# A change to a kernel

A Trainium2 kernel in raw Bass. Each change is traced through the code before it is run; then its result is given, and at the end why.

## The inputs

From the reference program:

~~~python
kernel_name = 'mk_hybrid_d1_jaxref_r8_c68f3c'
~~~

The reference program's inputs, by name, type and shape:

~~~text
L0_attn_a_x: float32 [4, 512, 128]
L0_attn_a_norm_w: float32 [2, 128]
L0_attn_a_in_proj_w: float32 [2, 512, 128]
L0_attn_a_conv_w: float32 [2, 256, 4]
L0_attn_a_conv_b: float32 [2, 256]
L0_attn_a_x_proj_w: float32 [2, 40, 256]
L0_attn_a_dt_w: float32 [2, 256, 8]
L0_attn_a_dt_b: float32 [2, 256]
L0_attn_a_A_log: float32 [2, 256, 16]
L0_attn_a_Dp: float32 [2, 256]
L0_attn_a_out_w: float32 [2, 128, 256]
L0_attn_b_Wq: float32 [128, 64]
L0_attn_b_Wk: float32 [128, 64]
L0_attn_b_Wg1: float32 [128, 16]
L0_attn_b_Wg2: float32 [16, 64]
L0_attn_b_Wv: float32 [128, 128]
L0_attn_b_Wg: float32 [128, 128]
L0_attn_b_bg: float32 [128]
L0_attn_b_Wo: float32 [128, 128]
L0_ffn_gate_w: float32 [8, 128]
L0_ffn_w1: float32 [8, 128, 512]
L0_ffn_b1: float32 [8, 512]
L0_ffn_w2: float32 [8, 512, 128]
L0_ffn_b2: float32 [8, 128]
~~~

## The kernel

This version passes the check below. Parts that the changes do not touch are left out, as marked.

~~~python
from contextlib import ExitStack
import numpy as np
import concourse.bass as bass
from concourse import mybir
P = 128
D = 128
B, SEQ = 4, 512
TOK = B * SEQ
NCH = 4
CH = TOK // NCH
LAYERS = 2
HALVES = 2
NST = 16
DTR = 8
KCONV = 4
BETA = 0.6
QTOK = 1024
SPAN = 64
UNITS = TOK // SPAN
UPB = SEQ // SPAN
GRP = 4
EXP, DFF, CAP = 8, 512, 320
SLOTS = EXP * CAP
NBLK = TOK // P
ST = SLOTS // P
GS = 4
NT = 3
FJ = DFF // P
HEADS, DK, DV = 16, 4, 8
GT = HEADS * DK * DV // P
EPS = 1e-5
FAR = 4096.0
# ... lines 33 to 35 left out
ALU = mybir.AluOpType
ACT = mybir.ActivationFunctionType
AX = mybir.AxisListType
SM = {}
_at = 0
for _name, _n in (("conv_w", LAYERS * HALVES * KCONV), ("conv_b", LAYERS * HALVES), ("dt_b", LAYERS * HALVES),
                  ("dp", LAYERS * HALVES), ("norm_w", LAYERS), ("a_log", LAYERS * HALVES * NST),
                  ("b1", EXP * FJ), ("bg", 1), ("gate", EXP)):
    SM[_name] = _at
    _at += _n
SMALL = _at
C_ID, C_AVG, C_AVG8, C_TRI, C_ONE, C_RAMP, C_EBASE, C_MASK, C_IOTA, C_CENTRE = range(10)
NCONST = 10
XW = 3 * 2 * NST + DTR
GQ, GK, GV, GG, GO, GG1, GEND = 0, 512, 1024, 1536, 1664, 1792, 1808
NORMS = [(True, None), (False, 0), (False, 1), (True, None), (True, None)]
def pieces(e):
    a = e * CAP
    out = []
    while a < (e + 1) * CAP:
        n = min(P - a % P, (e + 1) * CAP - a)
        out.append((a // P, a % P, n, a - e * CAP))
        a += n
    return out
def centred_before(k):
    return sum(c for c, _ in NORMS[:k])
def build(nc, io):
    with ExitStack() as ctx:
        def sb(name, shape, dt=F32):
            return ctx.enter_context(nc.sbuf_tensor(name, shape, dt))
        sems = {}
        def sem(name):
            if name not in sems:
                sems[name] = ctx.enter_context(nc.semaphore(name))
            return sems[name]
        X = sb("X", [P, TOK])
        F = sb("F", [P, 8 * TOK])
        BIG = sb("BIG", [P, 12 * TOK])
        STK = sb("STK", [P, TOK], BF16)
        SEL = sb("SEL", [P, NST, P], BF16)
        AUX = sb("AUX", [P, TOK])
        WIN = sb("WIN", [P, LAYERS, 4 * P])
        XPW = sb("XPW", [P, LAYERS, HALVES, XW])
        DTW = sb("DTW", [P, LAYERS, HALVES * P])
        WOUT = sb("WOUT", [P, LAYERS, HALVES, P])
        SMT = sb("SMT", [P, SMALL])
        CST = sb("CST", [P, NCONST, P])
        NEGA = sb("NEGA", [P, LAYERS * HALVES, NST])
        RTS = sb("RTS", [P, 9, NBLK])
        IDX = sb("IDX", [P, ST], U32)
        A0 = sb("A0", [P, HALVES * NST * (UNITS + 1)])
        PS = ctx.enter_context(nc.psum_tensor("PS", [P, 8, CH], F32))
# ... lines 88 to 91 left out
        RT = AUX[:, 0:10 * P].rearrange("p (i d) -> p i d", d=P)
        def tile(k):
            return BIG[:, (4 + k) * TOK:(5 + k) * TOK]
        XN = tile(7)
        def small(name, k=0):
            return SMT[:, SM[name] + k:SM[name] + k + 1]
        def ch(ap, c):
            return ap[:, c * CH:(c + 1) * CH]
        def flat(ap):
            return ap.rearrange("p a b -> p (a b)")
# ... lines 102 to 105 left out
        Y = u
        def slot(par, k):
            return BIG[:, (9 * par + k) * 1024:(9 * par + k + 1) * 1024].rearrange("p (m t) -> p m t", m=HALVES)
        def xpad(par):
            return BIG[:, (9 * par + 7) * 1024:(9 * par + 7) * 1024 + HALVES * (SEQ + 3)].rearrange(
                "p (m t) -> p m t", m=HALVES)
        def split_rest(par):
            return slot(par, 6)[0:96, 0, :]
        def split_mid(par):
            return slot(par, 5)[0:96, 0, :].bitcast(BF16)[:, 0:CH]
        def b_rows(par):
            return slot(par, 5)[0:NST, 1, :]
        def rank(par):
            return slot(par, 6)[:, 1, :]
# ... lines 120 to 143 left out
        centred = tile(4)
        sq_moe = tile(5)
        B2R = STK[:, :].bitcast(F32).rearrange("p (e d) -> p e d", e=EXP)
        GC = F[:, 8192:8192 + 2 * GT * P + HEADS * DK]
        GW = F[:, 9472:9472 + GEND]
        RED = GC[:, 0:GT * P].rearrange("p (g m) -> p g m", g=GT)
        SPR = GC[:, GT * P:2 * GT * P].rearrange("p (g m) -> p g m", g=GT)
        WG2 = GC[:, 2 * GT * P:2 * GT * P + HEADS * DK]
        token_dram = [nc.dram_tensor(f"tokens{k}", (TOK, D), F32, kind="Internal").ap() for k in (0, 1)]
        result_dram = [nc.dram_tensor(f"results{k}", (TOK, D), F32, kind="Internal").ap() for k in (0, 1)]
        def norm_input(k, c):
            if k == 0:
                return [(sem("x_loaded"), 16)]
            if k == 1:
                return [(sem("norm_out"), c + 1)]
            if k == 2:
                return [(sem("outproj_added"), c + 1)]
            if k == 3:
                return [(sem("moe_added"), c + 1)]
            return [(sem("o_copied"), c // 2 + 1)]
        def norm_buffers(k):
            src = tile(6) if k == 4 else X[:, :]
            dst = X[:, :] if k == 0 else (tile(6) if k == 4 else XN[:, :])
            t = {1: 4, 2: 0}.get(k, 3)
            return src, dst, tile(t), tile(t + 1), tile(t + 2)
        def norm_pe(pe, k):
            src, _, _, sq, _ = norm_buffers(k)
            avg = CST[:, C_AVG8, :] if k == 4 else avg_all
            if NORMS[k][0]:
                for c in range(NCH):
                    for s, v in norm_input(k, c):
                        pe.wait_ge(s, v)
                    pe.matmul(PS[:, c, :], avg, ch(src, c), start=True, stop=True).then_inc(sem("mean_ps"), 1)
            for c in range(NCH):
                pe.wait_ge(sem("squared"), NCH * k + c + 1)
                pe.matmul(PS[:, 4 + c, :], avg, ch(sq, c), start=True, stop=True).then_inc(sem("var_ps"), 1)
        def norm_act(act, k):
            src, _, xc, sq, rs = norm_buffers(k)
            for c in range(NCH):
                if NORMS[k][0]:
                    act.wait_ge(sem("centred"), NCH * centred_before(k) + c + 1)
                    a = xc
                else:
                    for s, v in norm_input(k, c):
                        act.wait_ge(s, v)
                    a = src
                nc.scalar.activation(ch(sq, c), ch(a, c), ACT.Square).then_inc(sem("squared"), 1)
            for c in range(NCH):
                act.wait_ge(sem("var_ps"), NCH * k + c + 1)
                nc.scalar.activation(ch(rs, c), PS[:, 4 + c, :], ACT.Ln, bias=eps_col).then_inc(sem("log_var"), 1)
            for c in range(NCH):
                act.wait_ge(sem("log_var"), NCH * k + c + 1)
                nc.scalar.activation(ch(rs, c), ch(rs, c), ACT.Exp, scale=-0.5).then_inc(sem("rstd"), 1)
        def norm_dve(dve, k):
            src, dst, xc, _, rs = norm_buffers(k)
            centre, w = NORMS[k]
            if centre:
                for c in range(NCH):
                    dve.wait_ge(sem("mean_ps"), NCH * centred_before(k) + c + 1)
                    nc.vector.tensor_tensor(ch(xc, c), ch(src, c), PS[:, c, :], ALU.subtract).then_inc(sem("centred"), 1)
            for c in range(NCH):
                dve.wait_ge(sem("rstd"), NCH * k + c + 1)
                if centre:
                    dve.wait_ge(sem("centred"), NCH * centred_before(k) + c + 1)
                    nc.vector.tensor_tensor(ch(dst, c), ch(xc, c), ch(rs, c), ALU.mult).then_inc(sem("norm_out"), 1)
                else:
                    nc.vector.scalar_tensor_tensor(out=ch(dst, c), in0=ch(src, c), scalar=small("norm_w", w),
                                                   in1=ch(rs, c), op0=ALU.mult, op1=ALU.mult).then_inc(sem("norm_out"), 1)
        def rows_until(k, h):
            return NT * EXP * k + sum(1 for e in range(EXP) for tl, _, _, _ in pieces(e) if tl <= h)
        def norm_done(k, c=NCH - 1):
            return NCH * k + c + 1
        eps_tile = sb("EPSC", [P, 2])
        eps_col = eps_tile[:, 0:1]
        block = ctx.enter_context(nc.Block())
        @block.sync
        def _(sp):
            sp.dma_start(CST[:, :, :], io["consts"]).then_inc(sem("consts_loaded"), 16)
            sp.dma_start(X[:, :], io["x"]).then_inc(sem("x_loaded"), 16)
            sp.dma_start(SMT[:, :], io["small"]).then_inc(sem("small_loaded"), 16)
            sp.dma_start(WIN[:, :, :], io["w_in"]).then_inc(sem("mamba_loaded"), 16)
            sp.dma_start(XPW[:, :, :, :], io["w_x"]).then_inc(sem("mamba_loaded"), 16)
            sp.dma_start(DTW[96:96 + DTR + 1, :, :], io["w_dt"]).then_inc(sem("mamba_loaded"), 16)
            sp.dma_start(WOUT[:, :, :, :], io["w_out"]).then_inc(sem("mamba_loaded"), 16)
            sp.dma_start(F[0:96, 0:NST * P], io["sel"]).then_inc(sem("sel_loaded"), 16)
            sp.wait_ge(sem("zeros"), 1)
            for k in (0, 1):
                sp.dma_start(result_dram[k].rearrange("(p r) d -> p (r d)", p=P),
                             F[:, 6144:6144 + TOK]).then_inc(sem("results_zeroed"), 16)
            for L in range(LAYERS):
                sp.wait_ge(sem("z_ps"), HALVES * NCH * (L + 1))
                for k in (0, 1):
                    sp.dma_start(rbm[k][SPAN:P, :], io["momentum"]).then_inc(sem("momentum_rows"), 16)
            sp.wait_ge(sem("gated"), LAYERS * UNITS)
            sp.wait_ge(sem("state1"), LAYERS * UNITS)
            sp.dma_start(XN[:, :], io["x"]).then_inc(sem("x_again"), 16)
            sp.dma_start(W1[:, :, :], io["w1"]).then_inc(sem("experts_loaded"), 16)
            sp.dma_start(W2[:, :, :, :], io["w2"]).then_inc(sem("experts_loaded"), 16)
            sp.dma_start(flat(B2R), io["b2"]).then_inc(sem("b2_loaded"), 16)
            for k in (0, 1):
                for c in range(NCH):
                    sp.wait_ge(sem("token_rows"), NBLK * k + 4 * (c + 1))
                    sp.dma_start(token_dram[k][c * CH:(c + 1) * CH, :].rearrange("(j p) d -> p j d", p=P),
                                 xtok[:, 4 * c:4 * c + 4, :]).then_inc(sem("tokens_stored"), 16)
                sp.wait_ge(sem("scattered"), 16 * ST * (k + 1))
                for c in range(NCH):
                    sp.dma_start(fetched[:, 4 * c:4 * c + 4, :],
                                 result_dram[k][c * CH:(c + 1) * CH, :].rearrange("(j p) d -> p j d", p=P)
                                 ).then_inc(sem(f"fetched{c}"), 16)
                if k == 0:
                    sp.dma_start(GW, io["w_gla"]).then_inc(sem("gla_loaded"), 16)
                    sp.dma_start(GC, io["gla_consts"]).then_inc(sem("gla_loaded"), 16)
            for c in range(NCH):
                sp.wait_ge(sem("moe_added"), NCH + c + 1)
                sp.dma_start(io["out"][:, c * CH:(c + 1) * CH], ch(X[:, :], c)).then_inc(sem("out_stored"), 16)
            sp.wait_ge(sem("tokens_stored"), 16 * NCH * 2)
            sp.wait_ge(sem("results_zeroed"), 32)
            sp.wait_ge(sem("scattered"), 16 * ST * 2)
            sp.wait_ge(sem("out_stored"), 16 * NCH)
# ... lines 263 to 270 left out
                    pool.wait_ge(sem("norm_out"), norm_done(0))
# ... lines 272 to 283 left out
                def split(c):
                    q = NCH * L + c
                    pool.wait_ge(sem("split_rest"), q + 1)
                    rest, mid = split_rest(c % 2), split_mid(c % 2)
                    part = slice(c * CH, (c + 1) * CH)
                    nc.gpsimd.tensor_copy(mid, rest).then_inc(sem("split_mid"), 1)
                    pool.wait_ge(sem("split_mid"), q + 1)
                    nc.gpsimd.tensor_copy(STK[32:64, part], mid[32:64, :]).then_inc(sem("split_done"), 1)
                    pool.wait_ge(sem("split_done"), 2 * q + 1)
                    nc.gpsimd.tensor_tensor(STK[64:96, part], rest[64:96, :], mid[64:96, :], ALU.subtract).then_inc(sem("split_done"), 1)
                    pool.wait_ge(sem("split_done"), 2 * q + 2)
                def sp_rest(c):
                    part = slice(c * CH, (c + 1) * CH)
                    pool.wait_ge(sem("sp_low"), NCH * L + c + 1)
                    pool.wait_ge(sem("sp_max"), NCH * L + c + 1)
                    nc.gpsimd.tensor_tensor(above[:, :, part], above[:, :, part], delta[:, :, part], ALU.subtract).then_inc(sem("sp_rest"), 1)
# ... lines 300 to 306 left out
                def inputs_of(s, base):
                    if not (isinstance(base, int) and base + s < 2):
                        pool.wait_ge(sem("ut_ps"), U0 + base + s - 1)
                    at = (base + s) * SPAN
                    sl = slice(at, at + SPAN) if isinstance(at, int) else bass.ds(at, SPAN)
                    nc.gpsimd.tensor_tensor(us[s % 2], delta[:, :, sl], xs[:, :, sl], ALU.mult).then_inc(sem("us_ready"), 1)
                def rows_of_b(s, base):
                    if not (isinstance(base, int) and base + s < 2):
                        pool.wait_ge(sem("v1_ps"), U0 + base + s - 1)
                        pool.wait_ge(sem("ut_ps"), U0 + base + s)
                    row = bt[:, base + s, :] if isinstance(base, int) else bt[:, bass.ds(base + s, 1), :].rearrange("p a n -> p (a n)")
                    nc.gpsimd.tensor_tensor(rbm[s % 2][0:SPAN, :].rearrange("p (n t) -> p n t", n=NST),
                                            CST[0:SPAN, C_MASK, 0:SPAN].unsqueeze(1).to_broadcast([SPAN, NST, SPAN]),
                                            row.unsqueeze(2).to_broadcast([SPAN, NST, SPAN]),
                                            ALU.mult).then_inc(sem("rb_ready"), 1)
                def fold(s, base):
                    p = prod[s % 2]
                    pool.wait_ge(sem("readout"), U0 + base + s + 1)
                    for h in (8, 4):
                        nc.gpsimd.tensor_tensor(p[:, :, 0:h, :], p[:, :, 0:h, :], p[:, :, h:2 * h, :], ALU.add
                                                ).then_inc(sem("folded"), 1)
                        if h == 8:
                            pool.wait_ge(sem("folded"), 2 * (U0 + base + s) + 1)
                def pool_slot(s, base, more=True):
                    if more:
                        inputs_of(s + 2, base)
                        rows_of_b(s + 2, base)
                    if not (isinstance(base, int) and base + s == 0):
                        fold(s - 1, base)
# ... lines 336 to 372 left out
        def _(act):
            chain = [0]
            def link(ins):
                chain[0] += 1
                ins.then_inc(sem("act_chain"), 1)
                act.wait_ge(sem("act_chain"), chain[0])
# ... lines 379 to 383 left out
            for L in range(LAYERS):
# ... lines 385 to 389 left out
                def inner_out(c):
                    q = NCH * L + c
                    for m in range(HALVES):
                        act.wait_ge(sem("inner_ps"), HALVES * q + m + 1)
                        if c >= 2:
                            act.wait_ge(sem("conv_done"), q - 1)
                        nc.scalar.activation(xpad(c % 2)[:, m, KCONV - 1:], PS[:, m, :], ACT.Copy).then_inc(sem("xb_out"), 1)
                def gate_out(c):
                    for m in range(HALVES):
                        act.wait_ge(sem("z_ps"), HALVES * (NCH * L + c) + m + 1)
                        nc.scalar.activation(ch(zs[:, m, :], c), PS[:, HALVES + m, :], ACT.Silu).then_inc(sem("z_out"), 1)
                def conv_out(c):
                    act.wait_ge(sem("conv_done"), NCH * L + c + 1)
                    nc.scalar.activation(xs[:, :, c * CH:(c + 1) * CH], slot(c % 2, 0), ACT.Silu).then_inc(sem("xs_ready"), 1)
                def small_out(c):
                    q = NCH * L + c
                    act.wait_ge(sem("xproj_ps"), q + 1)
                    nc.scalar.activation(rank(c % 2)[96:96 + DTR, :], PS[96:96 + DTR, 4, :], ACT.Copy).then_inc(sem("rank_ready"), 1)
                    nc.scalar.activation(b_rows(c % 2), PS[0:NST, 4, :], ACT.Copy).then_inc(sem("b_rows"), 1)
                def bt_out(c):
                    q = NCH * L + c
                    act.wait_ge(sem("bt_ps"), q + 1)
                    nc.scalar.activation(flat(bt[:, UPB * c:UPB * (c + 1), :]), PS[0:SPAN, 5, 0:UPB * NST], ACT.Copy
                                         ).then_inc(sem("bt_ready"), 1)
                def sp_abs(c):
                    act.wait_ge(sem("dt_ps"), NCH * L + c + 1)
                    nc.scalar.activation(delta[:, :, c * CH:(c + 1) * CH], PS[:, 6:8, :], ACT.Abs).then_inc(sem("sp_abs"), 1)
                def sp_max(c):
                    nc.scalar.activation(above[:, :, c * CH:(c + 1) * CH], PS[:, 6:8, :], ACT.Relu).then_inc(sem("sp_max"), 1)
                def sp_exp(c):
                    part = slice(c * CH, (c + 1) * CH)
                    act.wait_ge(sem("sp_abs"), NCH * L + c + 1)
                    nc.scalar.activation(delta[:, :, part], delta[:, :, part], ACT.Exp, scale=-1.0).then_inc(sem("sp_e"), 1)
                def skip_out(c):
                    act.wait_ge(sem("xs_ready"), NCH * L + c + 1)
                    for m in range(HALVES):
                        nc.scalar.activation(Y[:, m, c * CH:(c + 1) * CH], xs[:, m, c * CH:(c + 1) * CH], ACT.Copy,
                                             scale=small("dp", HALVES * L + m)).then_inc(sem("dx_ready"), 1)
# ... lines 428 to 453 left out
                def decays(gpar, part, tok0):
                    for j in range(8):
                        m, n = divmod(8 * part + j, NST)
                        sl = slice(tok0, tok0 + GRP * SPAN) if isinstance(tok0, int) else bass.ds(tok0, GRP * SPAN)
                        ins = nc.scalar.activation(
                            dec[gpar][:, m, :, n, 1:SPAN],
                            delta[:, m, sl].rearrange("p (j t) -> p j t", j=GRP)[:, :, 1:SPAN],
                            ACT.Exp, scale=NEGA[:, HALVES * L + m, n:n + 1])
                    if part == GRP - 1:
                        ins.then_inc(sem("decays_ready"), 1)
                def act_slot(s, base, group=True, turned=True):
                    if turned:
                        act.wait_ge(sem("ut_ps"), U0 + base + s + 3)
                        act.wait_ge(sem("v1_ps"), U0 + base + s + 1)
                        nc.scalar.activation(ut[s % 2][0:SPAN + NST, :], PS[0:SPAN + NST, 6, 0:256], ACT.Copy).then_inc(sem("ut_out"), 1)
                    if group:
                        g = s // GRP + 1
                        if s % GRP == 0 and not (isinstance(base, int) and base + s < GRP):
                            act.wait_ge(sem("state1"), U0 + base + s)
                        decays(g % 2, s % GRP, base * SPAN + g * GRP * SPAN)
                act.wait_ge(sem("zero_set"), 2)
                for part in range(GRP):
# ... lines 476 to 481 left out
                    if part == 2:
                        act.wait_ge(sem("dec_zeroed"), 2 * L + 2)
                        act.wait_ge(sem("a0_arg"), L + 1)
                        nc.scalar.activation(a0[:, :, :, 0:UNITS], a0[:, :, :, 0:UNITS], ACT.Exp).then_inc(sem("a0_exp"), 1)
                act_slot(0, 0)
                act_slot(1, 0)
# ... lines 488 to 491 left out
                    act_slot(s, UNITS - UPB, s < GRP, s + 2 < UPB)
            def moe(k):
                for c in range(NCH):
                    act.wait_ge(sem("centred_ps"), NCH * k + c + 1)
                    nc.scalar.activation(ch(sq_moe, c), PS[:, c, :], ACT.Square).then_inc(sem("moe_squared"), 1)
                act.wait_ge(sem("token_var_ps"), k + 1)
                nc.scalar.activation(RTS[:, 8, :], PS[:, 1, 256:256 + NBLK], ACT.Sqrt, bias=eps_col).then_inc(sem("token_std"), 1)
                act.wait_ge(sem("token_rstd"), k + 1)
                for t in range(NBLK):
                    act.wait_ge(sem("rows_ps"), NCH * k + t // 4 + 1)
                    nc.scalar.activation(xtok[:, t, :], PS[:, 4 + t // 4, t % 4 * P:(t % 4 + 1) * P], ACT.Copy,
                                         scale=RTS[:, 8, t:t + 1]).then_inc(sem("token_rows"), 1)
                act.wait_ge(sem("shifted"), k + 1)
                nc.scalar.activation(RT[:, 1, :], RT[:, 0, :], ACT.Exp).then_inc(sem("route_exp"), 1)
                for e in range(EXP):
                    for j in range(FJ):
                        act.wait_ge(sem("hid_ps"), FJ * (EXP * k + e) + j + 1)
                        if e >= 2 and j == 0:
                            act.wait_ge(sem("rows_made"), NT * (EXP * k + e - 1))
                        nc.scalar.activation(hid[e % 2][:, j, :], PS[:, 2 + j, 0:CAP], ACT.Relu,
                                             bias=small("b1", FJ * e + j)).then_inc(sem("hidden"), 1)
            moe(0)
            norm_act(act, 3)
            act.wait_ge(sem("gla_loaded"), 32)
            act.wait_ge(sem("rank16_ps"), 2)
            nc.scalar.activation(tile(5)[0:16, 0:QTOK], flat(PS[0:16, 0:2, :]), ACT.Copy).then_inc(sem("rank16"), 1)
            act.wait_ge(sem("kg_ps"), NCH)
            gates = tile(0)[:, 0:QTOK]
            link(nc.scalar.activation(gates, flat(PS[:, 4:6, :]), ACT.Abs))
            link(nc.scalar.activation(gates, gates, ACT.Exp, scale=-1.0))
            nc.scalar.activation(tile(1)[:, 0:QTOK], gates, ACT.Ln, bias=1.0).then_inc(sem("kg_log"), 1)
            def copy_o(th):
                act.wait_ge(sem("o_part"), GT * (th + 1))
                nc.scalar.activation(tile(6)[:, th * QTOK:(th + 1) * QTOK], flat(PS[:, 6:8, :]), ACT.Copy
                                     ).then_inc(sem("o_copied"), 1)
            def copy_v(i):
                act.wait_ge(sem("v_ps"), i + 1)
                if i >= 2:
                    act.wait_ge(sem("kv_done"), i - 1)
                nc.scalar.activation(zs[:, 0, (i % 2) * QTOK:(i % 2 + 1) * QTOK], flat(PS[:, 2:4, :]), ACT.Copy
                                     ).then_inc(sem("v_out"), 1)
            copy_v(0)
            act.wait_ge(sem("log_gate"), 1)
            nc.scalar.activation(gates, tile(2)[:, 0:QTOK], ACT.Exp, scale=1.0 / 16).then_inc(sem("gla_decay"), 1)
            copy_v(1)
            for c in range(NCH):
                act.wait_ge(sem("gate_ps"), c + 1)
                nc.scalar.activation(ch(xs[:, 0, :], c), PS[:, 6 + c % 2, :], ACT.Silu, bias=small("bg")).then_inc(sem("gate_out"), 1)
            for i in range(2 * GT):
                if i >= 2:
# ... lines 542 to 548 left out
        def _(dve):
            chain = [0]
            def link(ins):
                chain[0] += 1
                ins.then_inc(sem("dve_chain"), 1)
                dve.wait_ge(sem("dve_chain"), chain[0])
# ... lines 555 to 558 left out
            for L in range(LAYERS):
                norm_dve(dve, 1 + L)
                def sp_low(c):
                    q = NCH * L + c
                    part = slice(c * CH, (c + 1) * CH)
                    dve.wait_ge(sem("sp_e"), q + 1)
                    nc.vector.tensor_scalar(one_e[:, :, part], delta[:, :, part], 1.0, None, ALU.add).then_inc(sem("sp_u"), 1)
                    dve.wait_ge(sem("sp_u"), q + 1)
                    nc.vector.scalar_tensor_tensor(out=delta[:, :, part], in0=one_e[:, :, part], scalar=-1.0, in1=delta[:, :, part],
                                                   op0=ALU.add, op1=ALU.subtract).then_inc(sem("sp_low"), 1)
# ... lines 569 to 627 left out
                def dve_slot(s, base, groups):
# ... lines 629 to 646 left out
                    nc.vector.tensor_tensor(prod[par].rearrange("p m n t -> p m (n t)"), state.rearrange("p m n t -> p m (n t)"),
                                            flat(PS[:, 4:6, :]).unsqueeze(1).to_broadcast([P, HALVES, NST * SPAN]),
                                            ALU.mult).then_inc(sem("readout"), 1)
                    if not (isinstance(base, int) and base + s < 2):
                        gate(s - 2, base)
                def gate(s, base):
                    dve.wait_ge(sem("y_ps"), U0 + base + s + 1)
                    at = (base + s) * SPAN
                    sl = slice(at, at + SPAN) if isinstance(at, int) else bass.ds(at, SPAN)
                    nc.vector.tensor_tensor(Y[:, :, sl], PS[:, 7, 0:2 * SPAN].rearrange("p (m t) -> p m t", m=HALVES), zs[:, :, sl],
                                            ALU.mult).then_inc(sem("gated"), 1)
                dve_slot(0, 0, 0)
                dve_slot(1, 0, 0)
# ... lines 660 to 664 left out
                def add_projected(c):
                    dve.wait_ge(sem("outproj_ps"), NCH * L + c + 1)
                    nc.vector.tensor_tensor(ch(X[:, :], c), ch(X[:, :], c), PS[:, c, :], ALU.add).then_inc(sem("outproj_added"), 1)
                add_projected(0)
                gate(UPB - 2, UNITS - UPB)
# ... lines 670 to 675 left out
            for c in range(NCH):
                nc.vector.tensor_tensor(ch(X[:, :], c), ch(X[:, :], c), ch(XN, c), ALU.add).then_inc(sem("stream_added"), 1)
            def by_block(ap):
                return ap.rearrange("p (b e) -> p b e", e=EXP)
            def over(ap):
                return ap.unsqueeze(2).to_broadcast([P, NBLK, EXP])
            def moe(k):
                for c in range(NCH):
                    dve.wait_ge(sem("moe_squared"), NCH * k + c + 1)
                    nc.vector.tensor_copy(ch(centred, c), PS[:, c, :]).then_inc(sem("moe_centred"), 1)
                R = [RT[:, i, :] for i in range(10)]
                S = [RTS[:, i, :] for i in range(8)]
                dve.wait_ge(sem("token_std"), k + 1)
                nc.vector.reciprocal(RTS[:, 8, :], RTS[:, 8, :]).then_inc(sem("token_rstd"), 1)
                dve.wait_ge(sem("token_rstd"), k + 1)
                dve.wait_ge(sem("logits_ps"), k + 1)
                lg = R[9]
                link(nc.vector.tensor_tensor(by_block(lg), by_block(PS[:, 0, 0:P]), over(RTS[:, 8, :]), ALU.mult))
                link(nc.vector.tensor_reduce(S[0], by_block(lg), AX.X, ALU.max))
                nc.vector.tensor_tensor(by_block(R[0]), by_block(lg), over(S[0]), ALU.subtract).then_inc(sem("shifted"), 1)
                dve.wait_ge(sem("shifted"), k + 1)
                link(nc.vector.scalar_tensor_tensor(out=R[2], in0=R[0], scalar=0.0, in1=CST[:, C_RAMP, :],
                                                    op0=ALU.is_equal, op1=ALU.mult))
                link(nc.vector.tensor_reduce(S[1], by_block(R[2]), AX.X, ALU.max))
                nc.vector.tensor_tensor(by_block(R[3]), by_block(R[2]), over(S[1]), ALU.is_equal).then_inc(sem("chosen"), 1)
                dve.wait_ge(sem("counts_ps"), k + 1)
                tot = by_block(PS[:, 2, 0:P]).rearrange("p b e -> p e b")
                link(nc.vector.tensor_copy(R[4].rearrange("p (e b) -> p e b", b=NBLK), tot))
                link(nc.vector.memset(R[5], 1.0))
                link(nc.vector.memset(R[5].rearrange("p (e b) -> p e b", b=NBLK)[:, :, 0:1], 0.0))
                link(nc.vector.tensor_tensor_scan(R[6], R[5], R[4], 0.0, ALU.mult, ALU.add))
                link(nc.vector.tensor_tensor(R[6], R[6], R[4], ALU.subtract))
# ... lines 708 to 717 left out
                link(nc.vector.tensor_scalar(S[1], S[6], 1.0 / P, None, ALU.mult))
                dve.wait_ge(sem("route_exp"), k + 1)
                link(nc.vector.tensor_reduce(S[7], by_block(R[1]), AX.X, ALU.add))
                link(nc.vector.tensor_tensor(passed, S[1].unsqueeze(2).to_broadcast([P, NBLK, ST + 1]),
# ... lines 722 to 732 left out
                link(nc.vector.scalar_tensor_tensor(out=R[6][:, 0:ST], in0=PS[:, 3, 0:ST], scalar=64.0, in1=R[6][:, 0:ST],
                                                    op0=ALU.mult, op1=ALU.add))
                nc.vector.tensor_scalar(IDX[:, :], R[6][:, 0:ST], FAR, None, ALU.add).then_inc(sem("indices_ready"), 1)
                link(nc.vector.reciprocal(S[3], S[7]))
                link(nc.vector.tensor_tensor(S[7], S[3], S[5], ALU.mult))
                for t in range(NBLK):
                    nc.vector.tensor_scalar(diag[:, t, :], ident, S[7][:, t:t + 1], None, ALU.mult).then_inc(sem("diagonals"), 1)
                def turned(g):
                    dve.wait_ge(sem("disp_ps"), ST // GS * k + g + 1)
                    nc.vector.tensor_copy(xdisp[:, g * CH:(g + 1) * CH], PS[:, g % 2, :]).then_inc(sem("dispatched"), 1)
                turned(0)
                turned(1)
# ... lines 745 to 751 left out
            def made(k, e):
                if k == 0 and e == 0:
                    dve.wait_ge(sem("b2_loaded"), 16)
                dve.wait_ge(sem("rows2_ps"), EXP * k + e + 1)
                for i, (h, a, n, _) in enumerate(pieces(e)):
                    nc.vector.tensor_tensor(rows_out[a:a + n, h, :], PS[a:a + n, 6 + e % 2, i * P:(i + 1) * P],
                                            B2R[a:a + n, e, :], ALU.add).then_inc(sem("rows_made"), 1)
            moe(0)
            norm_dve(dve, 3)
            dve.wait_ge(sem("rank16_ps"), NCH)
            nc.vector.tensor_copy(tile(5)[0:16, QTOK:TOK], flat(PS[0:16, 2:4, :])).then_inc(sem("rank16"), 1)
            dve.wait_ge(sem("kg_log"), 1)
            nc.vector.scalar_tensor_tensor(out=tile(2)[:, 0:QTOK], in0=flat(PS[:, 4:6, :]), scalar=0.0,
                                           in1=tile(1)[:, 0:QTOK], op0=ALU.min, op1=ALU.subtract).then_inc(sem("log_gate"), 1)
            dve.wait_ge(sem("gla_decay"), 1)
            nc.vector.memset(tile(0)[:, 0:QTOK:SEQ], 0.0).then_inc(sem("gla_decay0"), 1)
            for i in range(2 * GT):
                vt = zs[:, 0, (i % 2) * QTOK:(i % 2 + 1) * QTOK]
# ... lines 770 to 774 left out
                nc.vector.scalar_tensor_tensor(out=kv, in0=flat(PS[:, 0:2, :]), scalar=DK ** -0.5, in1=vt,
                                               op0=ALU.mult, op1=ALU.mult).then_inc(sem("kv_done"), 1)
                dve.wait_ge(sem("decay_ps"), i + 1)
                dve.wait_ge(sem("kv_done"), i + 1)
                nc.vector.tensor_tensor_scan(st, flat(PS[:, 4:6, :]), kv, 0.0, ALU.mult, ALU.add).then_inc(sem("gla_state"), 1)
                dve.wait_ge(sem("q_ps"), i + 1)
                dve.wait_ge(sem("gla_state"), i + 1)
                if i >= 2:
                    dve.wait_ge(sem("o_part"), i - 1)
                nc.vector.tensor_tensor(out, st, flat(PS[:, 0:2, :]), ALU.mult).then_inc(sem("qs_done"), 1)
            norm_dve(dve, 4)
            dve.wait_ge(sem("gate_out"), NCH)
            dve.wait_ge(sem("norm_out"), norm_done(4))
            for c in range(NCH):
                nc.vector.tensor_tensor(ch(xs[:, 1, :], c), ch(tile(6), c), ch(xs[:, 0, :], c), ALU.mult).then_inc(sem("o_gated"), 1)
            for c in range(NCH):
                dve.wait_ge(sem("attn_ps"), c + 1)
                nc.vector.tensor_tensor(ch(X[:, :], c), ch(X[:, :], c), PS[:, c, :], ALU.add).then_inc(sem("attn_added"), 1)
            moe(1)
        @block.tensor
        def _(pe):
            def mm(out, lhsT, rhs, start=True, stop=True):
                return nc.tensor.matmul(out, lhsT, rhs, start=start, stop=stop)
            pe.wait_ge(sem("consts_loaded"), 16)
            norm_pe(pe, 0)
            for L in range(LAYERS):
                norm_pe(pe, 1 + L)
                if L == 0:
                    pe.wait_ge(sem("mamba_loaded"), 64)
                def in_proj(c, part):
                    q = NCH * L + c
                    pe.wait_ge(sem("norm_out"), norm_done(1 + L, c))
                    for m in range(HALVES):
                        if c > 0:
                            pe.wait_ge(sem("z_out" if part else "xb_out"), HALVES * (q - 1) + m + 1)
                        k = HALVES * part + m
                        mm(PS[:, k, :], WIN[:, L, k * P:(k + 1) * P], ch(XN, c)).then_inc(sem("z_ps" if part else "inner_ps"), 1)
                def x_proj(c):
                    q = NCH * L + c
                    part = slice(c * CH, (c + 1) * CH)
                    pe.wait_ge(sem("xs_ready"), q + 1)
                    if c:
                        pe.wait_ge(sem("rank_ready"), q)
                        pe.wait_ge(sem("split_rest"), q)
                        pe.wait_ge(sem("bt_ready"), q)
                    for m in range(HALVES):
                        ins = mm(PS[0:XW, 4, :], XPW[:, L, m, :], xs[:, m, part], m == 0, m == HALVES - 1)
                    ins.then_inc(sem("xproj_ps"), 1)
# ... lines 823 to 866 left out
                def sum_y(s, base):
                    pe.wait_ge(sem("folded"), 2 * (U0 + base + s) + 2)
                    if not (isinstance(base, int) and base + s == 0):
                        pe.wait_ge(sem("gated"), U0 + base + s)
                    at = (base + s) * SPAN
                    sl = slice(at, at + SPAN) if isinstance(at, int) else bass.ds(at, SPAN)
                    mm(PS[:, 7, 0:2 * SPAN], ident, Y[:, :, sl], True, False)
                    for n in range(4):
                        ins = mm(PS[:, 7, 0:2 * SPAN], ident, prod[s % 2][:, :, n, :], False, n == 3)
                    ins.then_inc(sem("y_ps"), 1)
                def out_proj(c):
                    pe.wait_ge(sem("gated"), U0 + UPB * (c + 1))
                    for m in range(HALVES):
                        ins = mm(PS[:, c, :], WOUT[:, L, m, :], Y[:, m, c * CH:(c + 1) * CH], m == 0, m == HALVES - 1)
                    ins.then_inc(sem("outproj_ps"), 1)
# ... lines 882 to 925 left out
            def moe(k):
                for c in range(NCH):
                    pe.wait_ge(sem("stream_added" if k == 0 else "attn_added"), c + 1)
                    mm(PS[:, c, :], CST[:, C_CENTRE, :], ch(X[:, :], c)).then_inc(sem("centred_ps"), 1)
                pe.wait_ge(sem("moe_centred"), NCH * (k + 1))
                for t in range(NBLK):
                    ins = mm(PS[:, 1, 256 + t:257 + t], sq_moe[:, t * P:(t + 1) * P], CST[:, C_AVG, 0:1])
                ins.then_inc(sem("token_var_ps"), 1)
                for t in range(NBLK):
                    ins = mm(PS[:, 0, EXP * t:EXP * (t + 1)], centred[:, t * P:(t + 1) * P],
                             SMT[:, SM["gate"]:SM["gate"] + EXP])
                ins.then_inc(sem("logits_ps"), 1)
                for c in range(NCH):
                    for t in range(4):
                        ins = nc.tensor.transpose(PS[:, 4 + c, t * P:(t + 1) * P],
                                                  centred[:, (4 * c + t) * P:(4 * c + t + 1) * P], ident)
                    ins.then_inc(sem("rows_ps"), 1)
                pe.wait_ge(sem("chosen"), k + 1)
                mm(PS[:, 1, 0:P], CST[:, C_TRI, :], RT[:, 3, :])
                mm(PS[:, 2, 0:P], CST[:, C_ONE, :], RT[:, 3, :]).then_inc(sem("counts_ps"), 1)
                for t in range(NBLK):
                    pe.wait_ge(sem("row_hot"), NBLK * k + t + 1)
                    ins = mm(PS[:, 3, 0:2 * ST], row_hot[:, t, :], tile_hot[:, t].rearrange("p i h -> p (i h)"),
                             t == 0, t == NBLK - 1)
                ins.then_inc(sem("index_ps"), 1)
                pe.wait_ge(sem("indices_ready"), k + 1)
                pe.wait_ge(sem("token_rows"), NBLK * (k + 1))
                if k == 0:
                    pe.wait_ge(sem("experts_loaded"), 32)
                def turn_rows(g):
                    pe.wait_ge(sem(f"gathered{g}"), 16 * GS * (k + 1))
                    if g >= 2:
                        pe.wait_ge(sem("dispatched"), ST // GS * k + g - 1)
                    for i in range(GS):
                        ins = nc.tensor.transpose(PS[:, g % 2, i * P:(i + 1) * P], rows_in[:, GS * g + i, :], ident)
                    ins.then_inc(sem("disp_ps"), 1)
                def first_layer(e):
                    pe.wait_ge(sem("dispatched"), ST // GS * k + ((e + 1) * CAP + CH - 1) // CH)
                    for j in range(FJ):
                        if e:
                            pe.wait_ge(sem("hidden"), FJ * (EXP * k + e - 1) + j + 1)
                        mm(PS[:, 2 + j, 0:CAP], W1[:, e, j * P:(j + 1) * P], xdisp[:, e * CAP:(e + 1) * CAP]
                           ).then_inc(sem("hid_ps"), 1)
                def second_layer(e):
                    pe.wait_ge(sem("hidden"), FJ * (EXP * k + e + 1))
                    if e >= 2:
                        pe.wait_ge(sem("rows_made"), NT * (EXP * k + e - 1))
                    for i, (_, a, n, s0) in enumerate(pieces(e)):
                        for j in range(FJ):
                            ins = mm(PS[a:a + n, 6 + e % 2, i * P:(i + 1) * P], hid[e % 2][:, j, s0:s0 + n], W2[:, e, j, :],
                                     j == 0, j == FJ - 1)
                    ins.then_inc(sem("rows2_ps"), 1)
# ... lines 978 to 996 left out
                pe.wait_ge(sem("norm_out"), norm_done(3, c))
                mm(PS[0:16, c, :], GW[:, GG1:GG1 + 16], ch(XN[:, :], c)).then_inc(sem("rank16_ps"), 1)
            pe.wait_ge(sem("norm_out"), norm_done(3))
            def gate(c):
                mm(PS[:, 6 + c % 2, :], GW[:, GG:GG + P], ch(XN[:, :], c)).then_inc(sem("gate_ps"), 1)
# ... lines 1002 to 1007 left out
            def part(i, bank, w0):
                th, g = divmod(i, GT)
                for j in range(2):
                    a = th * QTOK + j * CH
                    ins = mm(PS[:, bank + j, :], GW[:, w0 + g * P:w0 + (g + 1) * P], XN[:, a:a + CH])
                return ins
            def values(i):
                if i:
                    pe.wait_ge(sem("v_out"), i)
                part(i, 2, GV).then_inc(sem("v_ps"), 1)
            def keys(i):
                if i:
                    pe.wait_ge(sem("qs_done"), i)
                part(i, 0, GK).then_inc(sem("k_ps"), 1)
            def decay(i):
                th, g = divmod(i, GT)
                if i:
                    pe.wait_ge(sem("gla_state"), i)
                for j in range(2):
                    ins = mm(PS[:, 4 + j, :], SPR[th * kr:(th + 1) * kr, g, :],
                             tile(0)[th * kr:(th + 1) * kr, j * CH:(j + 1) * CH])
                ins.then_inc(sem("decay_ps"), 1)
            def read_out(i):
                th, g = divmod(i, GT)
                pe.wait_ge(sem("qs_done"), i + 1)
                if i == GT:
                    pe.wait_ge(sem("o_copied"), 1)
                for j in range(2):
                    ins = nc.tensor.matmul(PS[:, 6 + j, :], RED[:, g, :],
                                           tile(2)[:, (i % 2) * QTOK + j * CH:(i % 2) * QTOK + (j + 1) * CH],
                                           start=g == 0, stop=g == GT - 1)
                ins.then_inc(sem("o_part"), 1)
# ... lines 1040 to 1058 left out
            for c in range(NCH):
                pe.wait_ge(sem("o_gated"), c + 1)
                mm(PS[:, c, :], GW[:, GO:GO + P], ch(xs[:, 1, :], c)).then_inc(sem("attn_ps"), 1)
            moe(1)
_SHAPES = {
# ... lines 1064 to 1068 left out
def _constants():
# ... lines 1070 to 1077 left out
    lag = i[None, :SPAN] - i[:SPAN, None]
    c[:SPAN, C_MASK, :SPAN] = np.where(lag >= 0, BETA ** np.maximum(lag, 0).astype(np.float64), 0.0)
    momentum = np.eye(NST)[:, :, None] * BETA ** (1.0 + np.arange(SPAN))
    c[:, C_EBASE] = (i % EXP) * CAP - 1
    c[:, C_IOTA] = i[None]
    c[:, C_CENTRE] = np.eye(P) - 1.0 / D
    number = P * np.arange(NBLK)[None] + i[:, None] - FAR
    c[:, C_MASK, 64:64 + 2 * NBLK] = np.stack([number // 64, number % 64], 2).reshape(P, -1)
    k, r = np.arange(96), np.arange(NST)
    sel = np.repeat((k[:, None] % 32 == NST + r[None]).astype(np.float32)[:, :, None], P, 2).reshape(96, -1)
    g, row = np.arange(GT), np.arange(P)
    head = g[:, None] * (P // (DK * DV)) + row[None] // (DK * DV)
    dk, dv = row // DV % DK, row % DV
# ... lines 1091 to 1095 left out
def kernel(**inputs):
# ... lines 1097 to 1102 left out
    consts, sel, momentum, red, spr = _constants()
    def halves(v):
        v = v.reshape(LAYERS, HALVES, P, -1)
        return v.transpose(2, 0, 1, 3).reshape(P, -1)
# ... lines 1107 to 1134 left out
    io, host = {}, {}
    for name, shape in _SHAPES.items():
        host[f"in_{name}"] = np.ascontiguousarray(arrays[name])
        assert host[f"in_{name}"].shape == shape, (name, host[f"in_{name}"].shape, shape)
        io[name] = nc.dram_tensor(f"in_{name}", shape, F32, kind="ExternalInput").ap()
    io["out"] = nc.dram_tensor("out_x", (P, TOK), F32, kind="ExternalOutput").ap()
# ... lines 1141 to 1144 left out
~~~

## The check

Each version is built for the chip and then run in the instruction-level simulator with its race detector on. The run must end, and the outputs must be finite and agree with the reference within bounds. A version can fail by a data race, a semaphore race, a deadlock, NaN or inf, wrong values, a read of memory that it has not written, or a refusal by the build. The simulator fills memory that was never written with NaN and refuses most reads of bytes that still belong to an earlier tile.

## Change 1, to the kernel above

~~~diff
--- before.py
+++ after.py
@@ -44,8 +44,8 @@
     SM[_name] = _at
     _at += _n
 SMALL = _at
-C_ID, C_AVG, C_AVG8, C_TRI, C_ONE, C_RAMP, C_EBASE, C_MASK, C_IOTA, C_CENTRE = range(10)
-NCONST = 10
+C_ID, C_AVG, C_AVG8, C_TRI, C_ONE, C_RAMP, C_EBASE, C_MASK, C_IOTA, C_CENTRE, C_CENTRE8 = range(11)
+NCONST = 11
 XW = 3 * 2 * NST + DTR
 GQ, GK, GV, GG, GO, GG1, GEND = 0, 512, 1024, 1536, 1664, 1792, 1808
 NORMS = [(True, None), (False, 0), (False, 1), (True, None), (True, None)]
@@ -153,7 +153,7 @@
         result_dram = [nc.dram_tensor(f"results{k}", (TOK, D), F32, kind="Internal").ap() for k in (0, 1)]
         def norm_input(k, c):
             if k == 0:
-                return [(sem("x_loaded"), 16)]
+                return [(sem(f"x_loaded{c}"), 16)]
             if k == 1:
                 return [(sem("norm_out"), c + 1)]
             if k == 2:
@@ -165,29 +165,32 @@
             src = tile(6) if k == 4 else X[:, :]
             dst = X[:, :] if k == 0 else (tile(6) if k == 4 else XN[:, :])
             t = {1: 4, 2: 0}.get(k, 3)
-            return src, dst, tile(t), tile(t + 1), tile(t + 2)
+            return src, dst, tile(t + 1), tile(t + 2)
         def norm_pe(pe, k):
-            src, _, _, sq, _ = norm_buffers(k)
+            src, _, sq, _ = norm_buffers(k)
             avg = CST[:, C_AVG8, :] if k == 4 else avg_all
+            centring = CST[:, C_CENTRE8 if k == 4 else C_CENTRE, :]
             if NORMS[k][0]:
                 for c in range(NCH):
                     for s, v in norm_input(k, c):
                         pe.wait_ge(s, v)
-                    pe.matmul(PS[:, c, :], avg, ch(src, c), start=True, stop=True).then_inc(sem("mean_ps"), 1)
+                    pe.matmul(PS[:, c, :], centring, ch(src, c), start=True, stop=True).then_inc(sem("centred"), 1)
+            if k == 0:
+                pe.wait_ge(sem("consts_loaded"), 32)
             for c in range(NCH):
                 pe.wait_ge(sem("squared"), NCH * k + c + 1)
                 pe.matmul(PS[:, 4 + c, :], avg, ch(sq, c), start=True, stop=True).then_inc(sem("var_ps"), 1)
         def norm_act(act, k):
-            src, _, xc, sq, rs = norm_buffers(k)
+            src, _, sq, rs = norm_buffers(k)
             for c in range(NCH):
                 if NORMS[k][0]:
                     act.wait_ge(sem("centred"), NCH * centred_before(k) + c + 1)
-                    a = xc
+                    a = PS[:, c, :]
                 else:
                     for s, v in norm_input(k, c):
                         act.wait_ge(s, v)
-                    a = src
-                nc.scalar.activation(ch(sq, c), ch(a, c), ACT.Square).then_inc(sem("squared"), 1)
+                    a = ch(src, c)
+                nc.scalar.activation(ch(sq, c), a, ACT.Square).then_inc(sem("squared"), 1)
             for c in range(NCH):
                 act.wait_ge(sem("var_ps"), NCH * k + c + 1)
                 nc.scalar.activation(ch(rs, c), PS[:, 4 + c, :], ACT.Ln, bias=eps_col).then_inc(sem("log_var"), 1)
@@ -195,17 +198,12 @@
                 act.wait_ge(sem("log_var"), NCH * k + c + 1)
                 nc.scalar.activation(ch(rs, c), ch(rs, c), ACT.Exp, scale=-0.5).then_inc(sem("rstd"), 1)
         def norm_dve(dve, k):
-            src, dst, xc, _, rs = norm_buffers(k)
+            src, dst, _, rs = norm_buffers(k)
             centre, w = NORMS[k]
-            if centre:
-                for c in range(NCH):
-                    dve.wait_ge(sem("mean_ps"), NCH * centred_before(k) + c + 1)
-                    nc.vector.tensor_tensor(ch(xc, c), ch(src, c), PS[:, c, :], ALU.subtract).then_inc(sem("centred"), 1)
             for c in range(NCH):
                 dve.wait_ge(sem("rstd"), NCH * k + c + 1)
                 if centre:
-                    dve.wait_ge(sem("centred"), NCH * centred_before(k) + c + 1)
-                    nc.vector.tensor_tensor(ch(dst, c), ch(xc, c), ch(rs, c), ALU.mult).then_inc(sem("norm_out"), 1)
+                    nc.vector.tensor_tensor(ch(dst, c), PS[:, c, :], ch(rs, c), ALU.mult).then_inc(sem("norm_out"), 1)
                 else:
                     nc.vector.scalar_tensor_tensor(out=ch(dst, c), in0=ch(src, c), scalar=small("norm_w", w),
                                                    in1=ch(rs, c), op0=ALU.mult, op1=ALU.mult).then_inc(sem("norm_out"), 1)
@@ -218,8 +216,11 @@
         block = ctx.enter_context(nc.Block())
         @block.sync
         def _(sp):
-            sp.dma_start(CST[:, :, :], io["consts"]).then_inc(sem("consts_loaded"), 16)
-            sp.dma_start(X[:, :], io["x"]).then_inc(sem("x_loaded"), 16)
+            sp.dma_start(CST[:, C_CENTRE, :], io["consts"][:, C_CENTRE, :]).then_inc(sem("centring_loaded"), 16)
+            for c in range(NCH):
+                sp.dma_start(ch(X[:, :], c), io["x"][:, c * CH:(c + 1) * CH]).then_inc(sem(f"x_loaded{c}"), 16)
+            sp.dma_start(CST[:, 0:C_CENTRE, :], io["consts"][:, 0:C_CENTRE, :]).then_inc(sem("consts_loaded"), 16)
+            sp.dma_start(CST[:, C_CENTRE8, :], io["consts"][:, C_CENTRE8, :]).then_inc(sem("consts_loaded"), 16)
             sp.dma_start(SMT[:, :], io["small"]).then_inc(sem("small_loaded"), 16)
             sp.dma_start(WIN[:, :, :], io["w_in"]).then_inc(sem("mamba_loaded"), 16)
             sp.dma_start(XPW[:, :, :, :], io["w_x"]).then_inc(sem("mamba_loaded"), 16)
@@ -502,7 +503,7 @@
                     nc.scalar.activation(xtok[:, t, :], PS[:, 4 + t // 4, t % 4 * P:(t % 4 + 1) * P], ACT.Copy,
                                          scale=RTS[:, 8, t:t + 1]).then_inc(sem("token_rows"), 1)
                 act.wait_ge(sem("shifted"), k + 1)
-                nc.scalar.activation(RT[:, 1, :], RT[:, 0, :], ACT.Exp).then_inc(sem("route_exp"), 1)
+                nc.scalar.activation(RT[:, 1, :], RT[:, 1, :], ACT.Exp).then_inc(sem("route_exp"), 1)
                 for e in range(EXP):
                     for j in range(FJ):
                         act.wait_ge(sem("hid_ps"), FJ * (EXP * k + e) + j + 1)
@@ -685,19 +686,18 @@
                     nc.vector.tensor_copy(ch(centred, c), PS[:, c, :]).then_inc(sem("moe_centred"), 1)
                 R = [RT[:, i, :] for i in range(10)]
                 S = [RTS[:, i, :] for i in range(8)]
-                dve.wait_ge(sem("token_std"), k + 1)
-                nc.vector.reciprocal(RTS[:, 8, :], RTS[:, 8, :]).then_inc(sem("token_rstd"), 1)
-                dve.wait_ge(sem("token_rstd"), k + 1)
                 dve.wait_ge(sem("logits_ps"), k + 1)
-                lg = R[9]
-                link(nc.vector.tensor_tensor(by_block(lg), by_block(PS[:, 0, 0:P]), over(RTS[:, 8, :]), ALU.mult))
+                lg = PS[:, 0, 0:P]
                 link(nc.vector.tensor_reduce(S[0], by_block(lg), AX.X, ALU.max))
-                nc.vector.tensor_tensor(by_block(R[0]), by_block(lg), over(S[0]), ALU.subtract).then_inc(sem("shifted"), 1)
-                dve.wait_ge(sem("shifted"), k + 1)
+                link(nc.vector.tensor_tensor(by_block(R[0]), by_block(lg), over(S[0]), ALU.subtract))
                 link(nc.vector.scalar_tensor_tensor(out=R[2], in0=R[0], scalar=0.0, in1=CST[:, C_RAMP, :],
                                                     op0=ALU.is_equal, op1=ALU.mult))
                 link(nc.vector.tensor_reduce(S[1], by_block(R[2]), AX.X, ALU.max))
                 nc.vector.tensor_tensor(by_block(R[3]), by_block(R[2]), over(S[1]), ALU.is_equal).then_inc(sem("chosen"), 1)
+                dve.wait_ge(sem("token_std"), k + 1)
+                nc.vector.reciprocal(RTS[:, 8, :], RTS[:, 8, :]).then_inc(sem("token_rstd"), 1)
+                dve.wait_ge(sem("token_rstd"), k + 1)
+                nc.vector.tensor_tensor(by_block(R[1]), by_block(R[0]), over(RTS[:, 8, :]), ALU.mult).then_inc(sem("shifted"), 1)
                 dve.wait_ge(sem("counts_ps"), k + 1)
                 tot = by_block(PS[:, 2, 0:P]).rearrange("p b e -> p e b")
                 link(nc.vector.tensor_copy(R[4].rearrange("p (e b) -> p e b", b=NBLK), tot))
@@ -795,7 +795,7 @@
         def _(pe):
             def mm(out, lhsT, rhs, start=True, stop=True):
                 return nc.tensor.matmul(out, lhsT, rhs, start=start, stop=stop)
-            pe.wait_ge(sem("consts_loaded"), 16)
+            pe.wait_ge(sem("centring_loaded"), 16)
             norm_pe(pe, 0)
             for L in range(LAYERS):
                 norm_pe(pe, 1 + L)
@@ -929,12 +929,12 @@
                     mm(PS[:, c, :], CST[:, C_CENTRE, :], ch(X[:, :], c)).then_inc(sem("centred_ps"), 1)
                 pe.wait_ge(sem("moe_centred"), NCH * (k + 1))
                 for t in range(NBLK):
-                    ins = mm(PS[:, 1, 256 + t:257 + t], sq_moe[:, t * P:(t + 1) * P], CST[:, C_AVG, 0:1])
-                ins.then_inc(sem("token_var_ps"), 1)
-                for t in range(NBLK):
                     ins = mm(PS[:, 0, EXP * t:EXP * (t + 1)], centred[:, t * P:(t + 1) * P],
                              SMT[:, SM["gate"]:SM["gate"] + EXP])
                 ins.then_inc(sem("logits_ps"), 1)
+                for t in range(NBLK):
+                    ins = mm(PS[:, 1, 256 + t:257 + t], sq_moe[:, t * P:(t + 1) * P], CST[:, C_AVG, 0:1])
+                ins.then_inc(sem("token_var_ps"), 1)
                 for c in range(NCH):
                     for t in range(4):
                         ins = nc.tensor.transpose(PS[:, 4 + c, t * P:(t + 1) * P],
@@ -1081,6 +1081,7 @@
     c[:, C_EBASE] = (i % EXP) * CAP - 1
     c[:, C_IOTA] = i[None]
     c[:, C_CENTRE] = np.eye(P) - 1.0 / D
+    c[:, C_CENTRE8] = np.eye(P) - (i[:, None] // DV == i[None] // DV) / DV
     number = P * np.arange(NBLK)[None] + i[:, None] - FAR
     c[:, C_MASK, 64:64 + 2 * NBLK] = np.stack([number // 64, number % 64], 2).reshape(P, -1)
     k, r = np.arange(96), np.arange(NST)
~~~

### Trace

1. The hunks in order.
 - Constants: `C_CENTRE8` is index 10, `NCONST` 11, so CST grows 512 B per partition.
 - `norm_input(0, c)` uses `x_loaded{c}`.
 - `norm_buffers` drops tile(t).
 - `norm_pe` centres with a matmul into banks 0-3 and increments `centred`. For k=0 it waits `consts_loaded` 32 before the variance.
 - `norm_act` squares from PSUM.
 - `norm_dve` loses the subtract and multiplies PSUM by rs.
 - Sync: seven input DMAs replace two. `centring_loaded` is new.
 - ACT `moe`: Exp in place on RT[:,1].
 - DVE `moe`: max, shift and `chosen` come from raw logits in bank 0. `token_std`, the reciprocal and `shifted` move after `chosen`.
 - PE start: waits `centring_loaded`.
 - PE `moe`: logits (bank 0) now precede token variance (bank 1, columns 256-271).
 - `_constants`: fills C_CENTRE8.

2. Space. X 8192, F 65536, BIG 98304, STK 4096, SEL 4096, AUX 8192 and WIN 4096 give 192512. XPW 1664, DTW 2048, WOUT 2048, SMT 135*4=540, CST 5632, NEGA 256, RTS 576, IDX 80, A0 32*33*4=4224 and EPSC 8 give 17076. The total is 209588 B. The Trainium skill's SBUF page gives about 208 KiB usable. The printed allocations fit with about 3,200 B over.

3. Loads. Is every constant present before its first read? Index 9 arrives under `centring_loaded`; 0:9 and 10 under `consts_loaded`, total 32. PE waits 16 on the first before `PS[:, c, :], centring, ch(src, c)`, and `pe.wait_ge(sem("consts_loaded"), 32)` before reading `avg_all`. Waiting for the full sum of two DMAs cannot be met by a partial mix. Each X chunk has its own semaphore. Whether an unseen line still waits on `x_loaded`, `mean_ps` or `consts_loaded` 16 is not shown.

4. Norm values. `C_CENTRE` is I - 1/128, symmetric, so lhsT.T @ src is src minus its mean. `C_CENTRE8` subtracts the mean over each block of DV=8 rows, the grouping the k=4 norm needs. Operands are SBUF fp32 and the output is 512 fp32 columns, one bank. The DVE multiply has one PSUM input (`PS[:, c, :]`) and rs in SBUF, within the one-PSUM-tensor-input rule.

5. Do banks 0-3 survive until the later DVE read? For k=0, the next shown writer is `in_proj`, which waits norm_done(1, 0)=5, above the four of norm 0. For k=3, the rank16 matmul on bank c waits norm_done(3,c)=12+c+1, which is exactly that chunk's multiply. For k=4, the attention matmul waits `o_gated`, and DVE gates only after norm_out 20. These closures cover the printed writers; lines 1040 to 1058 are hidden.

6. Does DVE see the centred data without its own `centred` wait? ACT waits `centred` before Square, PE waits `squared`, ACT waits `var_ps` and `log_var`, and DVE waits `rstd`. The chain covers chunk c: k=0, c=0 has centred 1, squared 1, var_ps 1, rstd 1; k=4, c=3 has centred 12, rstd 20. The in-place writes to X (k=0) and tile(6) (k=4) also follow the PE read through it. ACT's read of bank c ends before DVE's begins.

7. MoE arithmetic. Row maximum and equality to zero on raw logits pick the same expert, since the token scale is positive. R[1] becomes (lg - max)*rstd and ACT exponentiates it in place after `shifted`, then DVE sums after `route_exp`. The softmax argument is the same up to rounding. R[0] is linked before both its readers. RTS[:,8] is reciprocated after `token_std` and read after `token_rstd`.

8. Deadlock question in MoE. PE issues logits, variance and transposes without needing `chosen`. DVE reaches `chosen` from `logits_ps`, then waits `token_std`, which ACT gives after `token_var_ps`. ACT then waits `token_rstd`, and later `shifted`. No cycle appears in the shown lines.

9. Bank 1 in MoE. PE writes the variance to `PS[:, 1, 256 + t:257 + t]` and increments `token_var_ps`. ACT then reads `PS[:, 1, 256:256 + NBLK]` in the Sqrt. Later PE does `pe.wait_ge(sem("chosen"), k + 1)` and `mm(PS[:, 1, 0:P], CST[:, C_TRI, :], RT[:, 3, :])`. Is the Sqrt read finished before that write?
 Before the change, DVE did `dve.wait_ge(sem("token_std"), k + 1)` ahead of everything leading to `chosen`, so `chosen` implied the Sqrt had completed.
 After it, the chain to `chosen` is `logits_ps`, reduce, subtract, `scalar_tensor_tensor`, reduce, is_equal. None waits on ACT's Sqrt; the `token_std` wait comes after `chosen`.

10. Can another wait restore that order? Between `token_var_ps` and the C_TRI matmul, PE has 16 transposes into banks 4-7 and only the `chosen` wait. `row_hot` and `token_rows` come after the matmul. DVE earlier waited `moe_squared`, which precedes the Sqrt on ACT and says nothing of it. So for k=0 `chosen` can reach 1 with `token_std` at 0, and for k=1 2 with `token_std` at 1.

11. Do the disjoint columns save it? Columns 256-271 and 0-127 do not overlap. Both lie in bank 1 on all 128 partitions. The Trainium skill's PSUM page says a TensorE write and a ScalarE read on one bank and quadrant collide even at disjoint columns, and asks for semaphore guarding by bank. The transposes give ACT time, so an actual overlap is not certain; time is not an order, though.

12. Remaining bank 0: DVE reads the logits in bank 0 while PE writes the variance to bank 1 and the transposes to 4-7, so no conflict. ACT's Sqrt in bank 1 against DVE in bank 0 is also clean.

13. Weighing. The norm rewrite, the loads and the routing values close on the printed lines. One unordered pair remains: ACT Sqrt reading bank 1 and PE's C_TRI matmul writing bank 1, met first in `moe(0)`. A detector that judges by ordering per bank would report it; one that judges by actual overlap might let it through. The forecast is a data race by PSUM bank conflict.

Verdict before the run: it fails with a data race (chance of passing: 36 in 100).

### Result

The version failed with a data race.

~~~text
PsumBankConflict: PSUM bank conflict (core 0): Activation READ(PS) and the earlier PE WRITE(PS) both use PSUM bank 1, partitions 0-31, and nothing orders them: the earlier instruction is PE instruction #2261 and engine Activation is only synchronized with PE instructions through #2244.
Prior Instruction I-5936 :  PE Matmult wait:S[chosen]>=1 out=[dt.float32@PS_set+512:[[4096, 128], [1, 128]]] in=[dt.float32@AUX_set+384:[[2048, 128], [1, 128]], dt.float32@CST_set+384:[[1408, 128], [1, 128]]] start_tensor_calc=True stop_tensor_calc=True tile_size=(128, 128) tile_position=(0, 0) 
Current Instruction I-2046 : ACT Activation wait:S[token_var_ps]>=1 out=[dt.float32@RTS_set+128:[[144, 128], [1, 16]]] in=[dt.float32@PS_set+768:[[4096, 128], [1, 16]], dt.float32@EPSC_set:[[2, 128], [1, 1]], 1, 0] func=ActivationFunctionType.Sqrt  update:S[token_std]++1
~~~

## Trying a fix

Steps 9 to 11 found this: PE #2261 (I-5936, `PS_set+512`) and the Sqrt (I-2046, `PS_set+768`) share bank 1. #2244 is the last variance matmul; sixteen transposes separate it from #2261. PE needs `token_std` before C_TRI; waiting there leaves the early DVE routing unchanged.

~~~diff
--- before.py
+++ after.py
@@ -942,4 +942,5 @@
                     ins.then_inc(sem("rows_ps"), 1)
                 pe.wait_ge(sem("chosen"), k + 1)
+                pe.wait_ge(sem("token_std"), k + 1)
                 mm(PS[:, 1, 0:P], CST[:, C_TRI, :], RT[:, 3, :])
                 mm(PS[:, 2, 0:P], CST[:, C_ONE, :], RT[:, 3, :]).then_inc(sem("counts_ps"), 1)
~~~

The Sqrt itself increments `token_std`, once per `moe`, so `k + 1` orders its bank 1 read before the C_TRI matmul in both calls. It needs only `token_var_ps`, which PE has already issued, so no cycle arises and no space changes. The other printed bank reuses close as traced. What remains is a fault in the later stages, which the stopped run never reached: norms 3 and 4, or left-out lines around the routing scratch. Chance of passing: 90 in 100.

The patched version passed the check.

The run confirms that PE's `token_std` wait clears the reported pair with every other part of the change kept; the patched version was not run on a chip. It cures the fault. It gives up the overlap of the Sqrt with the C_TRI matmul, and with the C_ONE matmul queued behind it. DVE could instead wait `token_std` just before the instruction that increments `chosen`, at the cost of delaying that instruction too.

## Why change 1 failed

The Trainium skill's PSUM page gives the rule: accesses by two engines to one bank and quadrant must be ordered, even at disjoint columns. Before the change DVE waited `token_std` ahead of computing `chosen`, so the `chosen` wait on PE also covered ACT's read.

A chip can be harmed: the page reports error 1004 and wrong read data when such accesses overlap. Whether these two overlap in time on a chip was not run.

The trace in hindsight. Steps 9 and 10 decided it, by following what `chosen` still implies once the `token_std` wait stands behind it. Step 11 rightly refused to let disjoint columns or the 16 transposes stand for an order.

These hold on a recount: the 209588 B total with about 3,200 B over, `centred` 12, `norm_out` 20, and the waits of 5 and 12+c+1.

Step 13's doubt whether a checker might let the pair through is settled: it reports missing order per bank. The doubts of steps 3 and 5 about hidden lines are settled for the simulator, since the patched version passes with the loads and the norm rewrite kept. The finding rested on no left-out line.

To carry over. When a wait is moved later to shorten a critical path, list every PSUM bank whose next access by another engine, read or write, relied on that wait through a chain of semaphores, and compare by bank and 32-partition quadrant rather than by column.
